# A change to a kernel

A Trainium2 kernel in raw Bass. Each change is traced through the code before it is run; then its result is given, and at the end why.

## The inputs

The reference program's inputs, by name, type and shape:

~~~text
x: float32 [8, 512, 256]
condB_zX: float32 [8]
condB_zY: float32 [8]
condB_zR: float32 [8]
itok_B_0_2: int32 [8]
L0_ffn_router_weight: float32 [256, 8]
L0_ffn_gate_up_proj: float32 [8, 256, 512]
L0_ffn_gate_up_proj_bias: float32 [8, 512]
L0_ffn_down_proj: float32 [8, 256, 256]
L0_ffn_down_proj_bias: float32 [8, 256]
L1_cond_W1: float32 [256, 64]
L1_cond_b1: float32 [64]
L1_cond_v: float32 [64]
L1_ffn_kernel: bfloat16 [256, 256]
L1_ffn_input_scale: float32 [1]
L1_ffn_kernel_scale: float32 [1]
L1_ffn_bias: bfloat16 [256]
~~~

## The kernel

This version passes the check below. Parts that the changes do not touch are left out, as marked.

~~~python
from contextlib import ExitStack
import concourse.bass as bass
from concourse import mybir
ALU = mybir.AluOpType
ACT = mybir.ActivationFunctionType
AX = mybir.AxisListType
F32 = mybir.dt.float32
F32R = mybir.dt.float32r
BF16 = mybir.dt.bfloat16
I32 = mybir.dt.int32
U32 = mybir.dt.uint32
P = 128
ALPHA, LIMIT = 1.702, 7.0
NEG = -1.0e30
EXPONENT_BITS = 0x7F800000
FP8_LEAST_NORMAL = 2.0 ** -6
FP8_GRID = 1.5 * 2.0 ** 20
ROW_BIG = 1.0e6
def later(n, s, k, unroll, count):
    if isinstance(n, int) and n == count - 1:
        return None
    return n + 1, (s + 1) % unroll, k + (1 if s == unroll - 1 else 0)
def steps_peeled(eng, count, unroll, step):
    last = count // unroll - 1
    for n in range(2 * unroll):
        step(n, n % unroll, n // unroll)
    with eng.Fori(2, last) as k:
        for s in range(unroll):
            step(k * unroll + s, s, k)
    for s in range(unroll):
        step(last * unroll + s, s, last)
    return last
def ds(i, n=1):
    return bass.ds(i, n)
def wait_count(eng, semaphore, count):
    if not isinstance(count, int) or count > 0:
        eng.wait_ge(semaphore, count)
def wait_alone(eng, semaphore, count, passed, passed_count):
    eng.wait_ge(passed, passed_count)
    eng.wait_ge(semaphore, count)
def steps(eng, count, unroll, step):
    for n in range(2 * unroll):
        step(n, n % unroll, n // unroll)
    with eng.Fori(2, count // unroll) as k:
        for s in range(unroll):
            step(k * unroll + s, s, k)
def earlier(n, s, k, back, unroll):
    if isinstance(n, int) and n < back:
        return None
    return n - back, (s - back) % unroll, k - (1 if s < back else 0)
def adaln_ffn_kernel(nc, x, zx, zy, zr, kinds, router_w, gate_up_w, gate_up_b, down_w, down_b,
                     w1, b1, v, ffn_k, in_scale, k_scale, ffn_b, out):
    B, S, H = x.shape
    E = router_w.shape[1]
    I = down_w.shape[1]
    A = w1.shape[1]
    F = ffn_k.shape[1]
    GU = 2 * I
    TB = S // P
    NT = B * TB
    KH, KI = H // P, I // P
    assert B == E and H == I == F == 256 and TB == 4 and B % 2 == 0
    UNROLL = 4
    MOST = (2 * B * S - E) // P + E
    NB = -(-MOST // UNROLL) * UNROLL
    T = B * S
    GT = 8
    MW = 2 * S - P
    x_v = x.rearrange("b (t p) h -> b p t h", p=P)
    out_v = out.rearrange("b (t p) h -> b p t h", p=P)
    gate_up_v = gate_up_w.rearrange("e (k p) f -> e p k f", p=P)
    down_v = down_w.rearrange("e (k p) h -> e p k h", p=P)
    u_rows = nc.dram_tensor("u_rows", [T, H], F32).ap()
    y_rows = nc.dram_tensor("y_rows", [2 * T, H], F32).ap()
    u_v = u_rows.rearrange("(b t p) h -> b p t h", p=P, t=TB)
    y_v = y_rows.rearrange("(c b t p) h -> c b p t h", p=P, t=TB, b=B)
    score_rows = nc.dram_tensor("score_rows", [B, S], F32).ap()
    max_rows = nc.dram_tensor("max_rows", [B, S], F32).ap()
    with ExitStack() as ctx:
        def sem(name):
            return ctx.enter_context(nc.semaphore(name))
        def memory(scope):
            return lambda name, shape, dt=F32: scope.enter_context(nc.sbuf_tensor(name, shape, dt))
        bank = [ctx.enter_context(nc.psum_tensor(f"bank{i}", [P, 512], F32)) for i in range(8)]
        sb = memory(ctx)
        X = sb("X", [P, NT, H + 1])
        tok_w = sb("tok_w", [P, 2, NT])
        ident = sb("ident", [P, P])
        with ExitStack() as ab:
# ... lines 90 to 92 left out
            dn_hi = sb("dn_hi", [P, E, KI, H], F32R)
            dn_lo = sb("dn_lo", [P, E, KI, H], F32R)
            gu_bias = sb("gu_bias", [2, 2, E, I], F32R)
            dn_bias = sb("dn_bias", [2, E, H], F32R)
            ones2 = sb("ones2", [2, P], F32R)
# ... lines 98 to 100 left out
            with ExitStack() as a:
                sb = memory(a)
                x_hi = sb("x_hi", [P, 2, TB, H], F32R)
                x_lo = sb("x_lo", [P, 2, TB, H], F32R)
                flow = sb("flow", [P, 2, TB, H])
                pair = sb("pair", [P, TB, H])
                uT = sb("uT", [P, KH, S])
                raw_gu = sb("raw_gu", [P, KH, GU])
                raw_dn = sb("raw_dn", [P, KI, H])
                raw_gb = sb("raw_gb", [P, E * GU // P])
                raw_db = sb("raw_db", [P, E * H // P])
                flat_gb = sb("flat_gb", [P, 2, E * GU // P], F32R)
                flat_db = sb("flat_db", [P, 2, E * H // P], F32R)
                diff_f = uT[:].rearrange("p k s -> p (k s)")[:, 0:5 * P].rearrange("p (m c) -> p m c", c=P)
                diff = sb("diff", [P, 5, P], F32R)
                above = sb("above", [P, P], BF16)
                ones_b = sb("ones_b", [P, P], BF16)
                zs = sb("zs", [P, 5, B])
                router_sb = sb("router_sb", [P, KH, E])
                logits = sb("logits", [P, TB, E])
                best = sb("best", [P, TB, 8])
                best_i = sb("best_i", [P, TB, 8], U32)
                top = sb("top", [P, NT, 2])
                top_i = sb("top_i", [P, NT, 2])
                expert_f = sb("expert_f", [P, E])
                pick = sb("pick", [P, 2, E, NT])
                picked = sb("picked", [P, E, NT], BF16)
                follow = sb("follow", [P, E, NT])
                totals = sb("totals", [P, E, NT])
                upto = sb("upto", [P, E, NT])
                ends = sb("ends", [P, 6, E])
                ends_i = sb("ends_i", [P, 2, E], I32)
                slot_i = sb("slot_i", [P, 3, 2, NT], I32)
                slot_q = sb("slot_q", [P, 2, NT])
                slot_b = sb("slot_b", [P, 2, NT])
                column_i = sb("column_i", [P, P], I32)
# ... lines 137 to 139 left out
                is_b_of = flow_row[:, 0:2 * GT * NB].bitcast(BF16).rearrange(
                    "p (d g v n) -> p d g v n", d=2, g=GT, v=2)
                is_b = flow_row[:, 2 * GT * NB:3 * GT * NB].bitcast(BF16).rearrange(
                    "p (d g n) -> p d g n", d=2, g=GT)
                tile_no = sb("tile_no", [P, 2 * NT], BF16)
                row_one = sb("row_one", [P, 1])
                pair_no = sb("pair_no", [P, 4, NB])
                row_i = sb("row_i", [P, 1], I32)
                row_f = sb("row_f", [P, 1])
                slot_f = sb("slot_f", [P, 2, NT])
                odds = sb("odds", [P, 3, NT])
                blk_i = sb("blk_i", [1, NB], I32)
                blk_f = sb("blk_f", [1, NB])
# ... lines 153 to 167 left out
        sb = memory(ctx)
# ... lines 169 to 208 left out
        pool_const = sem("pool_const")
        diff_step = sem("diff_step")
        z_loaded = sem("z_loaded")
        router_loaded = sem("router_loaded")
        z_step = sem("z_step")
        x_loaded = [sem(f"x_loaded{i}") for i in range(2)]
        w_loaded = sem("w_loaded")
        matrix_ready = sem("matrix_ready")
        x_hi_ready = sem("x_hi_ready")
        x_lo_ready = sem("x_lo_ready")
        flow_ready = sem("flow_ready")
        lap_ready = sem("lap_ready")
        pair_ready = sem("pair_ready")
# ... lines 222 to 226 left out
        logits_psum = sem("logits_psum")
        logits_ready = sem("logits_ready")
        best_step = sem("best_step")
        index_step = sem("index_step")
        top_ready = sem("top_ready")
        hi_ready = sem("hi_ready")
        raw_used = sem("raw_used")
        bias_loaded = sem("bias_loaded")
        bias_step = sem("bias_step")
        bias_placed = sem("bias_placed")
        route_step = sem("route_step")
        picked_ready = sem("picked_ready")
        ranks_ready = sem("ranks_ready")
# ... lines 240 to 300 left out
        ZX, ZY, ZR, ZRN, SLOPE = range(5)
# ... lines 302 to 304 left out
        rank_bank = bank[7][:, 0:E * NT].rearrange("p (e t) -> p e t", t=NT)
        total_bank = bank[1][:, 0:E * NT].rearrange("p (e t) -> p e t", t=NT)
        turn_bank = bank[0][:, 0:2 * NB].rearrange("p (v n) -> p v n", v=2)
        W_DMAS, BIAS_DMAS, PLACE_DMAS = 2, 2, 6
        MIDDLE, FIRST, LAST, BEFORE, AFTER = range(5)
        N_CONST_A = 9
        DIFF_STEPS = 14
        N_Z = 9
        C_DMAS = 9
        GROUPS = 2 * NT // GT
        block = ctx.enter_context(nc.Block())
        @block.sync
        def _(sp):
            for i, z in enumerate((zx, zy, zr)):
                sp.dma_start(zs[:, i, :], z.partition_broadcast(P)).then_inc(z_loaded, 16)
            sp.dma_start(router_sb[:], router_w.rearrange("(k p) e -> p k e", p=P)).then_inc(router_loaded, 16)
            sp.dma_start(raw_gb[:], gate_up_b.rearrange("e (a f) -> (e a) f", a=P // E)).then_inc(bias_loaded, 16)
            sp.dma_start(raw_db[:], down_b.rearrange("e (a f) -> (e a) f", a=P // E)).then_inc(bias_loaded, 16)
            def load(n, s, k):
                sp.dma_start(X[:, ds(n * TB, TB), 0:H],
                             x_v[ds(n)].rearrange("b p t h -> (b p) t h")).then_inc(x_loaded[s], 16)
                wait_count(sp, raw_used, 2 * n)
                sp.dma_start(raw_gu[:], gate_up_v[ds(n)].rearrange("e p k f -> (e p) k f")).then_inc(w_loaded, 16)
                sp.dma_start(raw_dn[:], down_v[ds(n)].rearrange("e p k h -> (e p) k h")).then_inc(w_loaded, 16)
            steps(sp, B, 2, load)
            sp.wait_ge(bias_step, 5)
            for half in range(2):
                for two in range(2):
                    part = E * GU // P // 2
                    sp.dma_start(gu_bias[half:half + 1, two].bitcast(F32).rearrange("r e i -> r (e i)"),
# ... lines 335 to 338 left out
            for s in range(UNROLL):
                sp.wait_ge(outs_stored[s], 16 * (NB // UNROLL))
            for dst, src in ((w1_sb[:], w1.rearrange("(k p) a -> p k a", p=P)),
                             (b1_sb[:], b1.rearrange("(a o) -> a o", o=1)),
# ... lines 343 to 348 left out
                             (bias_f[:], ffn_b.partition_broadcast(P))):
                sp.dma_start(dst, src).then_inc(c_loaded, 16)
            def load_y(n, s, k):
                wait_count(sp, mixed, n - 1)
                for c in range(2):
                    sp.dma_start(picks[:, s, c], y_v[c, ds(n)].rearrange("b p t h -> (b p) t h")).then_inc(y_loaded[s], 16)
                if (last := earlier(n, s, k, 1, 2)) is not None:
                    keep(*last)
            def keep(n, s, k):
                sp.wait_ge(xT_psum, 2 * n + 2)
                sp.dma_start(X[:, ds(n * TB, TB), 0:H], mix[:, s]).then_inc(mixed_kept[s], 16)
                sp.wait_ge(row_ready, n + 1)
                sp.dma_start(score_rows[ds(n), :], score_row[0:1, s, :]).then_inc(row_stored[s], 16)
            steps(sp, B, 2, load_y)
            keep(B - 1, 1, 0)
            for s in range(2):
                sp.wait_ge(row_stored[s], 16 * (B // 2))
            sp.dma_start(scores[:], score_rows).then_inc(scores_loaded, 16)
            sp.wait_ge(max_ready, 1)
            sp.dma_start(max_rows, row_max[:]).then_inc(max_stored, 16)
            sp.wait_ge(max_stored, 16)
            def spread_max(n, s, k):
                wait_count(sp, expo_ready, TB * (n - 1))
                sp.dma_start(neg_max[:, s, :],
                             max_rows[ds(n), :].rearrange("b s -> (b s)").partition_broadcast(P)).then_inc(max_loaded[s], 16)
            steps(sp, B, 2, spread_max)
        @block.gpsimd
        def _(pool):
            pool.memset(ident[:], 0.0).then_inc(pool_const, 1)
            pool.memset(diff_f, 0.0).then_inc(diff_step, 1)
            pool.memset(ones_b[:], 1.0).then_inc(pool_const, 1)
            pool.iota(column_i[:], [[1, P]], base=0, channel_multiplier=0).then_inc(pool_const, 1)
            pool.iota(slot_i[:, 2], [[NT, 2], [1, NT]], base=0, channel_multiplier=0).then_inc(pool_const, 1)
            pool.iota(row_i[:], [[0, 1]], base=0, channel_multiplier=1).then_inc(pool_const, 1)
            pool.iota(blk_i[:], [[P, NB]], base=0, channel_multiplier=0).then_inc(pool_const, 1)
# ... lines 384 to 402 left out
            def step_a(n, s, k):
                xn = X[:, ds(n * TB, TB), :]
                pool.wait_ge(x_hi_ready, n + 1)
                pool.tensor_tensor(x_lo[:, s], xn[:, :, 0:H], x_hi[:, s].bitcast(F32),
                                   ALU.subtract).then_inc(x_lo_ready, 1)
                wait_count(pool, flow_step, 2 * n)
                pool.tensor_tensor(pair[:, :, 1:H - 1], xn[:, :, 0:H - 2], xn[:, :, 2:H],
                                   ALU.add).then_inc(pair_ready, 1)
                pool.tensor_tensor(pair[:, :, 0:H:H - 1], xn[:, :, 1:H - 1:H - 3], xn[:, :, 1:H - 1:H - 3],
                                   ALU.add).then_inc(pair_ready, 1)
                pool.wait_ge(hi_ready, 2 * n + 2)
                pool.tensor_tensor(dn_lo[:, ds(n)].rearrange("p e k h -> p (e k) h"), raw_dn[:],
                                   dn_hi[:, ds(n)].bitcast(F32).rearrange("p e k h -> p (e k) h"),
                                   ALU.subtract).then_inc(raw_used, 1)
            steps(pool, B, 2, step_a)
            for g in range(GROUPS):
                pool.wait_ge(is_b_ready, 2 * g + 1)
                wait_count(pool, turned, g - 1)
                pool.tensor_tensor(is_b_of[:, g % 2, :, 1, :], is_b[:, g % 2],
                                   tile_no[:, g * GT:(g + 1) * GT].unsqueeze(2).broadcast_to([P, GT, NB]),
                                   ALU.mult).then_inc(is_b_tile, 1)
            pool.wait_ge(slots_ready, 2)
            for s in range(2):
                pool.wait_ge(u_kept[s], 16 * (B // 2))
            AHEAD = 2 * UNROLL
# ... lines 428 to 454 left out
            def step_c(n, s, k):
                if (last := earlier(n, s, k, 1, 2)) is not None:
                    add_bias(*last)
                pool.wait_ge(grid_ready, n + 1)
                pool.tensor_tensor(scaled[:], scaled[:], grid[:], ALU.add).then_inc(lifted, 1)
                pool.wait_ge(lifted, n + 1)
                wait_count(pool, quantT_psum, n)
                pool.tensor_tensor(quant[:], scaled[:], grid[:], ALU.subtract).then_inc(quant_ready, 1)
            def add_bias(n, s, k):
                pool.wait_ge(ffn_ready, 2 * n + 2)
                wait_count(pool, result_ready, n)
                pool.tensor_tensor(ffn_sum[:], ffn[:], bias_f[:].unsqueeze(1).broadcast_to([P, TB, F]),
                                   ALU.add).then_inc(ffn_sum_ready, 1)
# ... lines 468 to 470 left out
        def _(a):
            def step_a(n, s, k):
                a.wait_ge(x_loaded[s], 16 * (k + 1))
                wait_count(a, lap_ready, 2 * (n - 1))
                xn = X[:, ds(n * TB, TB), 0:H]
                a.activation(x_hi[:, s], xn, ACT.Copy).then_inc(x_hi_ready, 1)
                if not (isinstance(n, int) and n < 2):
                    a.wait_ge(u_kept[s], 16 * k)
                    a.wait_ge(uT_psum, 2 * n - 2)
                a.activation(flow[:, s], xn, ACT.Identity, scale=zs[:, ZRN, ds(n)],
                             bias=zs[:, SLOPE, ds(n)]).then_inc(flow_ready, 1)
                a.wait_ge(w_loaded, 16 * W_DMAS * (n + 1))
                a.activation(gu_hi[:, ds(n)].rearrange("p e k (two i) -> p (e k) two i", two=2),
                             raw_gu[:].rearrange("p k (i two) -> p k two i", two=2), ACT.Copy).then_inc(hi_ready, 1)
                a.activation(dn_hi[:, ds(n)].rearrange("p e k h -> p (e k) h"), raw_dn[:],
                             ACT.Copy).then_inc(hi_ready, 1)
                if (last := earlier(n, s, k, 1, 2)) is not None:
                    transposed(*last)
            def transposed(n, s, k):
                a.wait_ge(u_ready, n + 1)
                a.dma_start(u_v[ds(n)].rearrange("b p t h -> (b p) t h"), flow[:, s]).then_inc(u_kept[s], 16)
                wait_count(a, logits_psum, n)
                for half in range(KH):
                    a.wait_ge(uT_psum, 2 * n + half + 1)
                    a.activation(uT[:, half], uT_bank[half][:], ACT.Copy).then_inc(uT_ready, 1)
            a.wait_ge(z_step, 2)
            steps(a, B, 2, step_a)
            transposed(B - 1, 1, 0)
# ... lines 499 to 501 left out
            def rows_rounded(n, s, k):
                d = s % 2
                a.wait_ge(rowT_psum, n + 1)
                a.activation(rowT_hi[:, d], bank[2 + d][:, 0:KH * P].rearrange("p (k n) -> p k n", k=KH),
                             ACT.Copy).then_inc(rowT_hi_ready, 1)
            def step_b(n, s, k):
                if (last := earlier(n, s, k, 2, UNROLL)) is not None:
                    transposed_act(*last)
                if (after := later(n, s, k, UNROLL, NB)) is not None:
                    rows_rounded(*after)
                if (last := earlier(n, s, k, 3, UNROLL)) is not None:
                    finish_down(*last)
                activate(n, s, k)
            def activate(n, s, k):
                a.wait_ge(gate_ready, n + 1)
                a.activation(tanh[:, s % 2], gate[:, s % 2], ACT.Tanh, scale=ALPHA).then_inc(tanh_ready, 1)
            def transposed_act(n, s, k):
                a.wait_ge(actT_psum, n + 1)
                a.activation(actT_hi[:, s % 2],
                             bank[4 + s % 2][:, 0:KI * P].rearrange("p (k n) -> p k n", k=KI),
                             ACT.Copy).then_inc(actT_hi_ready, 1)
            def finish_down(n, s, k):
                a.wait_ge(down_psum, n + 1)
                if not (isinstance(n, int) and n < UNROLL):
                    a.wait_ge(outs_stored[s], 16 * k)
                a.activation(outs[:, s, :], bank[6 + s % 2][:, 0:H], ACT.Copy).then_inc(outs_ready, 1)
            rows_rounded(0, 0, 0)
            K = steps_peeled(a, NB, UNROLL, step_b)
# ... lines 530 to 535 left out
            def scores_of(n, s, k):
                for half in range(KH):
                    a.wait_ge(xT_psum, 2 * n + half + 1)
                    wait_count(a, hidden_psum, n)
                    a.activation(xT[:, half], bank[half][:], ACT.Copy).then_inc(xT_ready, 1)
                a.wait_ge(hidden_psum, n + 1)
                wait_count(a, score_psum, n)
                a.activation(hidden[:], bank[2][0:A, :], ACT.Tanh, bias=b1_sb[:, 0:1]).then_inc(hidden_ready, 1)
            steps(a, B, 2, scores_of)
            def pool_of(n, s, k):
                for l in range(TB):
                    a.wait_ge(expo_ready, TB * n + l + 1)
                    wait_count(a, pool_psum, TB * (n - 1))
                    a.activation(probs[:, s, l], expo[:, l % 2], ACT.Exp,
                                 bias=score_col[:, l, ds(n)]).then_inc(probs_ready, 1)
                if (last := earlier(n, s, k, 1, 2)) is not None:
                    finish(*last)
                if (last := earlier(n, s, k, 2, 2)) is not None:
                    store(*last)
            def finish(n, s, k):
                a.wait_ge(quantT_psum, n + 1)
                wait_count(a, ffn_psum, 2 * n)
                a.activation(quantT[:], bank[4][:].bitcast(BF16).rearrange("p (k n) -> p k n", k=KH),
                             ACT.Copy).then_inc(quantT_ready, 1)
                wait_count(a, ffn_sum_ready, n)
                for g in range(2):
                    a.wait_ge(ffn_psum, 2 * n + g + 1)
                    a.activation(ffn[:, 2 * g:2 * g + 2, :], bank[5 + g][:].rearrange("p (t f) -> p t f", f=F),
                                 ACT.Copy, scale=scales[:, 2:3]).then_inc(ffn_ready, 1)
            def store(n, s, k):
                a.wait_ge(result_ready, n + 1)
                a.dma_start(out_v[ds(n)].rearrange("b p t h -> (b p) t h"), result[:, s]).then_inc(result_stored[s], 16)
# ... lines 568 to 574 left out
        def _(pe):
# ... lines 576 to 594 left out
            def u_transposed(n, s, k):
                pe.wait_ge(u_ready, n + 1)
                wait_count(pe, uT_ready, 2 * n)
                for half in range(KH):
                    for t in range(TB):
                        mm = pe.transpose(uT_bank[half][:, t * P:(t + 1) * P],
                                          flow[:, s, t, half * P:(half + 1) * P], ident[:])
                    mm.then_inc(uT_psum, 1)
            def route(n, s, k):
                wait_count(pe, logits_ready, n)
                pe.wait_ge(uT_ready, 2 * n + 2)
                for t in range(TB):
                    for half in range(KH):
                        mm = pe.matmul(logit_bank[:, t, :], uT[:, half, t * P:(t + 1) * P], router_sb[:, half, :],
                                       start=(half == 0), stop=(half == KH - 1))
                mm.then_inc(logits_psum, 1)
            pe.wait_ge(pool_const, N_CONST_A)
            pe.wait_ge(matrix_ready, 1)
            pe.wait_ge(router_loaded, 16)
            steps(pe, B, 2, step_a)
            route(B - 2, 0, 0)
            u_transposed(B - 1, 1, 0)
            route(B - 1, 1, 0)
            pe.wait_ge(picked_ready, 1)
            pe.matmul(rank_bank, above[:], picked[:], start=True, stop=True)
            pe.matmul(total_bank, ones_b[:], picked[:], start=True, stop=True).then_inc(ranks_ready, 1)
            for g in range(GROUPS):
                pe.wait_ge(is_q_ready, g + 1)
                pe.wait_ge(is_b_ready, 2 * g + 2)
                pe.wait_ge(is_b_tile, g + 1)
                for j in range(GT):
                    mm = pe.matmul(turn_bank, is_q[:, g % 2, j, :], is_b_of[:, g % 2, j],
                                   start=(g == 0 and j == 0), stop=(g == GROUPS - 1 and j == GT - 1))
                mm.then_inc(turned, 1)
            def rows_transposed(n, s, k):
                pe.wait_ge(rows_loaded[s], 16 * (k + 1))
                for half in range(KH):
                    mm = pe.transpose(bank[2 + s % 2][:, half * P:(half + 1) * P],
                                      rows[:, s, half * P:(half + 1) * P], ident[:])
                mm.then_inc(rowT_psum, 1)
            def split_product(acc, hi, lo, w_hi, w_lo, bias, expert, parts):
                pe.matmul(acc, ones2[:], bias, start=True, stop=False)
                for part in range(parts):
                    for left, right in ((hi, w_hi), (lo, w_hi), (hi, w_lo)):
                        mm = pe.matmul(acc, left[:, part, :],
                                       right[:, ds(expert), part, :].rearrange("p e f -> p (e f)"),
                                       start=False, stop=(part == parts - 1 and right is w_lo))
                return mm
            def gate_up(n, s, k, expert):
                d = s % 2
                pe.wait_ge(rowT_lo_ready, n + 1)
                split_product(bank[d][:], rowT_hi[:, d], rowT_lo[:, d], gu_hi, gu_lo,
                              gu_bias[:, :, ds(expert), :].rearrange("r two e i -> r two (e i)"), expert, KH).then_inc(gu_psum, 1)
            def act_transposed(n, s, k):
                d = s % 2
                pe.wait_ge(act_ready, n + 1)
                for half in range(KI):
                    mm = pe.transpose(bank[4 + d][:, half * P:(half + 1) * P],
                                      act[:, d, half * P:(half + 1) * P], ident[:])
                mm.then_inc(actT_psum, 1)
            def down(n, s, k, expert):
                d = s % 2
                pe.wait_ge(actT_lo_ready, n + 1)
                split_product(bank[6 + d][:, 0:H], actT_hi[:, d], actT_lo[:, d], dn_hi, dn_lo,
                              dn_bias[:, ds(expert), :].rearrange("r e h -> r (e h)"), expert, KI).then_inc(down_psum, 1)
            def expert_of(n):
                return pe.value_load(block_expert[0:1, ds(n)], min_val=0, max_val=E - 1)
            def step_b(n, s, k):
                expert = expert_of(n)
                if (last := earlier(n, s, k, 3, UNROLL)) is not None:
                    down(*last, expert_of(last[0]))
                if (last := earlier(n, s, k, 2, UNROLL)) is not None:
                    act_transposed(*last)
                if (after := later(n, s, k, UNROLL, NB)) is not None:
                    rows_transposed(*after)
                gate_up(n, s, k, expert)
# ... lines 671 to 674 left out
            K = steps_peeled(pe, NB, UNROLL, step_b)
# ... lines 676 to 705 left out
            def pool_of(n, s, k):
                pe.wait_ge(probs_ready, TB * (n + 1))
                for j in range(TB):
                    wait_count(pe, pooled_ready, TB * (n - 1) + j + 1)
                    for l in range(TB):
                        mm = pe.matmul(bank[j][:, 0:H + 1], probs[:, s, l, j * P:(j + 1) * P],
                                       X[:, ds(n * TB + l), :].rearrange("p t h -> p (t h)"),
                                       start=(l == 0), stop=(l == TB - 1))
                    mm.then_inc(pool_psum, 1)
                if (last := earlier(n, s, k, 1, 2)) is not None:
                    finish(*last)
# ... lines 717 to 743 left out
        def _(dve):
            dve.wait_ge(z_loaded, 48)
            dve.tensor_scalar(zs[:, ZRN, :], zs[:, ZR, :], -1.0, None, ALU.mult).then_inc(z_step, 1)
            dve.scalar_tensor_tensor(out=zs[:, SLOPE, :], in0=zs[:, ZX, :], scalar=-2.0, in1=zs[:, ZR, :],
                                     op0=ALU.mult, op1=ALU.add).then_inc(z_step, 1)
            dve.wait_ge(pool_const, 6)
            dve.tensor_copy(row_f[:], row_i[:]).then_inc(z_step, 1)
            dve.tensor_copy(expert_f[:], column_i[:, 0:E]).then_inc(z_step, 1)
            dve.tensor_copy(blk_f[:], blk_i[:]).then_inc(z_step, 1)
            dve.wait_ge(z_step, 5)
            dve.tensor_scalar(row_one[:], row_f[:], 1.0, None, ALU.add).then_inc(z_step, 1)
            dve.tensor_copy(column[:], column_i[:]).then_inc(z_step, 1)
            dve.tensor_copy(tile_no[:], slot_i[:, 2].rearrange("p c t -> p (c t)")).then_inc(z_step, 1)
            dve.memset(follow[:], 1.0).then_inc(z_step, 1)
            dve.wait_ge(z_step, N_Z)
            dve.memset(follow[:, :, 0:1], 0.0).then_inc(z_step, 1)
            dve.memset(ones2[:].bitcast(F32), 1.0).then_inc(z_step, 1)
            dve.wait_ge(z_step, N_Z + 2)
            dve.wait_ge(diff_step, DIFF_STEPS)
            dve.tensor_copy(diff[:], diff_f).then_inc(matrix_ready, 1)
            dve.wait_ge(pool_const, N_CONST_A)
            dve.wait_ge(bias_loaded, 16 * BIAS_DMAS)
            dve.tensor_scalar(raw_gb[:, 1:E * GU // P:2], raw_gb[:, 1:E * GU // P:2], 1.0, None,
                              ALU.add).then_inc(bias_step, 1)
# ... lines 768 to 772 left out
            dve.tensor_tensor(flat_db[:, 1, :], raw_db[:], flat_db[:, 0, :].bitcast(F32),
                              ALU.subtract).then_inc(bias_step, 1)
            dve.wait_ge(bias_step, 4)
            dve.tensor_tensor(flat(1), mixed_gb, flat(0).bitcast(F32), ALU.subtract).then_inc(bias_step, 1)
            def step_a(n, s, k):
                u = flow[:, s]
                dve.wait_ge(flow_ready, n + 1)
                dve.tensor_tensor(u, u, X[:, ds(n * TB, TB), 0:H], ALU.mult).then_inc(flow_step, 1)
                dve.wait_ge(pair_ready, 2 * n + 2)
                dve.wait_ge(flow_step, 2 * n + 1)
# ... lines 783 to 787 left out
                    ug = u[:, 2 * g:2 * g + 2, :]
                    op = dve.scalar_tensor_tensor(out=ug, in0=lap[s][g][:].rearrange("p (t h) -> p t h", h=H),
                                                  scalar=zs[:, ZY, ds(n)], in1=ug, op0=ALU.mult, op1=ALU.add)
                op.then_inc(u_ready, 1)
                dve.wait_ge(hi_ready, 2 * n + 2)
                dve.tensor_tensor(gu_lo[:, ds(n)].rearrange("p e k (two i) -> p (e k) two i", two=2),
                                  raw_gu[:].rearrange("p k (i two) -> p k two i", two=2),
                                  gu_hi[:, ds(n)].bitcast(F32).rearrange("p e k (two i) -> p (e k) two i", two=2),
                                  ALU.subtract).then_inc(raw_used, 1)
                if (last := earlier(n, s, k, 2, 2)) is not None:
                    best_two(*last)
            def best_two(n, s, k):
                dve.wait_ge(logits_psum, n + 1)
                dve.tensor_copy(logits[:], logit_bank).then_inc(logits_ready, 1)
                wait_alone(dve, logits_ready, n + 1, z_step, N_Z)
                for t in range(TB):
                    op = dve.max(best[:, t], logits[:, t])
                op.then_inc(best_step, 1)
                wait_alone(dve, best_step, n + 1, z_step, N_Z)
                for t in range(TB):
                    op = dve.max_index(best_i[:, t], best[:, t], logits[:, t])
                op.then_inc(index_step, 1)
                dve.wait_ge(index_step, n + 1)
                dve.tensor_copy(top[:, ds(n * TB, TB), :], best[:, :, 0:2]).then_inc(top_ready, 1)
                dve.tensor_copy(top_i[:, ds(n * TB, TB), :], best_i[:, :, 0:2]).then_inc(top_ready, 1)
            K = steps_peeled(dve, B, 2, step_a)
            best_two(B - 2, 0, K)
            best_two(B - 1, 1, K)
            done = [0]
            def then(instruction):
                done[0] += 1
                instruction.then_inc(route_step, 1)
                dve.wait_ge(route_step, done[0])
            dve.wait_ge(top_ready, 2 * B)
            dve.tensor_tensor(odds[:, 0], top[:, :, 1], top[:, :, 0], ALU.subtract).then_inc(gap_ready, 1)
            for c in range(2):
                op = dve.tensor_tensor(pick[:, c], expert_f[:].unsqueeze(2).broadcast_to([P, E, NT]),
                                       top_i[:, :, c].unsqueeze(1).broadcast_to([P, E, NT]), ALU.is_equal)
            then(op)
            dve.tensor_tensor(picked[:], pick[:, 0], pick[:, 1], ALU.add).then_inc(picked_ready, 1)
            dve.wait_ge(ranks_ready, 1)
            then(dve.tensor_copy(totals[:], total_bank))
            flat = lambda m: m[:].rearrange("p e t -> p (e t)")
            then(dve.tensor_tensor_scan(flat(upto), flat(follow), flat(totals), 0.0, ALU.mult, ALU.add))
            COUNT, PADDED, END, FILLED, ONE = range(5)
            ends_of = lambda i: ends[:, i, :]
            dve.tensor_copy(ends_of(COUNT), upto[:, :, NT - 1])
            then(dve.memset(ends_of(ONE), 1.0))
            then(dve.tensor_scalar(ends_i[:, 0, :], ends_of(COUNT), float(P - 1), None, ALU.add))
            then(dve.tensor_scalar(ends_i[:, 1, :], ends_i[:, 0, :], 7, 7, ALU.logical_shift_right,
                                   ALU.logical_shift_left))
            then(dve.tensor_copy(ends_of(PADDED), ends_i[:, 1, :]))
            then(dve.tensor_tensor_scan(ends_of(END), ends_of(ONE), ends_of(PADDED), 0.0, ALU.mult, ALU.add))
            then(dve.tensor_tensor(ends_of(PADDED), ends_of(END), ends_of(PADDED), ALU.subtract))
            then(dve.tensor_tensor(ends_of(FILLED), ends_of(PADDED), ends_of(COUNT), ALU.add))
            then(dve.tensor_tensor(upto[:], upto[:], totals[:], ALU.subtract))
            then(dve.tensor_tensor(upto[:], upto[:], rank_bank, ALU.add))
            then(dve.tensor_tensor(upto[:], upto[:], ends_of(PADDED).unsqueeze(2).broadcast_to([P, E, NT]),
                                   ALU.add))
            for c in range(2):
                op = dve.tensor_tensor(pick[:, c], pick[:, c], upto[:], ALU.mult)
            then(op)
            for c in range(2):
                op = dve.tensor_reduce(slot_f[:, c, :], pick[:, c].rearrange("p e t -> p t e"), AX.X, ALU.add)
            then(op)
            then(dve.tensor_copy(slot_i[:, 0], slot_f[:]))
            dve.tensor_scalar(slot_i[:, 1], slot_i[:, 0], P - 1, None, ALU.bitwise_and)
# ... lines 855 to 860 left out
            for g in range(GROUPS):
# ... lines 862 to 870 left out
                dve.tensor_scalar(is_b_of[:, d, :, 0, :], is_b[:, d], row_one[:, 0:1], None,
                                  ALU.mult).then_inc(is_b_ready, 1)
            then(dve.tensor_tensor(blk_past, blk_f[:].unsqueeze(2).broadcast_to([1, NB, E]),
                                   ends[0:1, END, :].unsqueeze(1).broadcast_to([1, NB, E]), ALU.is_ge))
            then(dve.tensor_reduce(blk_e[:], blk_past, AX.X, ALU.add))
            dve.tensor_scalar(block_expert[:], blk_e[:], float(E - 1), None, ALU.min).then_inc(experts_ready, 1)
            NUMBER, OUTSIDE, SECOND, ROW = range(4)
# ... lines 878 to 887 left out
            then(dve.scalar_tensor_tensor(out=pair_no[:, ROW], in0=pair_no[:, NUMBER], scalar=-1.0,
                                          in1=pair_no[:, SECOND], op0=ALU.add, op1=ALU.add))
            dve.tensor_scalar(slot_src[:], pair_no[:, ROW], 0.0, None, ALU.max).then_inc(slots_ready, 1)
            dve.wait_ge(odds_ready, 1)
            then(dve.tensor_scalar(odds[:, 2], odds[:, 1], 1.0, None, ALU.add))
            then(dve.reciprocal(tok_w[:, 0, :], odds[:, 2]))
            then(dve.tensor_tensor(tok_w[:, 1, :], odds[:, 1], tok_w[:, 0, :], ALU.mult))
            def rows_low(n, s, k):
                d = s % 2
                dve.wait_ge(rowT_hi_ready, n + 1)
                dve.tensor_tensor(rowT_lo[:, d], bank[2 + d][:, 0:KH * P].rearrange("p (k n) -> p k n", k=KH),
                                  rowT_hi[:, d].bitcast(F32), ALU.subtract).then_inc(rowT_lo_ready, 1)
            def step_b(n, s, k):
                if (last := earlier(n, s, k, 2, UNROLL)) is not None:
                    act_low(*last)
                if (after := later(n, s, k, UNROLL, NB)) is not None:
                    rows_low(*after)
                if (last := earlier(n, s, k, 1, UNROLL)) is not None:
                    activated(*last)
                clip(n, s, k)
            def clip(n, s, k):
                d = s % 2
                dve.wait_ge(gu_psum, n + 1)
                dve.tensor_scalar(gate[:, d], bank[d][:, 0:I], LIMIT, 0.5, ALU.min,
                                  ALU.mult).then_inc(gate_ready, 1)
                dve.tensor_scalar(up[:, d], bank[d][:, I:GU], LIMIT + 1.0, 1.0 - LIMIT, ALU.min,
                                  ALU.max).then_inc(up_ready, 1)
                dve.wait_ge(up_ready, n + 1)
                dve.tensor_tensor(glu[:, d], gate[:, d], up[:, d], ALU.mult).then_inc(glu_ready, 1)
            def activated(n, s, k):
                d = s % 2
                dve.wait_ge(tanh_ready, n + 1)
                dve.wait_ge(glu_ready, n + 1)
                dve.scalar_tensor_tensor(out=act[:, d], in0=tanh[:, d], scalar=1.0, in1=glu[:, d],
                                         op0=ALU.add, op1=ALU.mult).then_inc(act_ready, 1)
            def act_low(n, s, k):
                d = s % 2
                dve.wait_ge(actT_hi_ready, n + 1)
                dve.tensor_tensor(actT_lo[:, d], bank[4 + d][:, 0:KI * P].rearrange("p (k n) -> p k n", k=KI),
                                  actT_hi[:, d].bitcast(F32), ALU.subtract).then_inc(actT_lo_ready, 1)
            rows_low(0, 0, 0)
            K = steps_peeled(dve, NB, UNROLL, step_b)
# ... lines 930 to 933 left out
            def table(instruction):
                tdone[0] += 1
                instruction.then_inc(table_step, 1)
                dve.wait_ge(table_step, tdone[0])
# ... lines 938 to 979 left out
            def copy_scores(n, s, k):
                dve.wait_ge(score_psum, n + 1)
                if not (isinstance(n, int) and n < 2):
                    dve.wait_ge(row_stored[s], 16 * k)
                dve.tensor_copy(score_row[:, s, :], bank[3][0:1, :]).then_inc(row_ready, 1)
                dve.tensor_copy(score_col[:, :, ds(n)].rearrange("p t n -> p (t n)"),
                                bank[4][:, 0:TB]).then_inc(col_ready, 1)
# ... lines 987 to 989 left out
            def stat(instruction):
                mdone[0] += 1
                instruction.then_inc(max_step, 1)
                dve.wait_ge(max_step, mdone[0])
            dve.wait_ge(scores_loaded, 16)
            LOWEST = -3.0e38
# ... lines 996 to 1007 left out
            def exponents(n, s, k):
                kind = dve.value_load(kind_row_i[0:1, 1, ds(n)], min_val=0, max_val=2)
                dve.wait_ge(max_loaded[s], 16 * (k + 1))
                for l in range(TB):
                    lo = S - P - P * l
                    wait_count(dve, probs_ready, TB * n + l - 1)
                    dve.tensor_tensor(expo[:, l % 2], neg_max[:, s, :],
                                      masks[:, ds(kind), lo:lo + S].rearrange("p m s -> p (m s)"),
                                      ALU.add).then_inc(expo_ready, 1)
# ... lines 1017 to 1038 left out
            def add_up(n, s, k):
                dve.wait_ge(ffn_sum_ready, n + 1)
                if not (isinstance(n, int) and n < 2):
                    dve.wait_ge(result_stored[s], 16 * k)
                dve.tensor_tensor(result[:, s], X[:, ds(n * TB, TB), 0:H], ffn_sum[:],
                                  ALU.add).then_inc(result_ready, 1)
# ... lines 1045 to 1047 left out
_INS = ["x", "condB_zX", "condB_zY", "condB_zR", "itok_B_0_2", "L0_ffn_router_weight", "L0_ffn_gate_up_proj",
        "L0_ffn_gate_up_proj_bias", "L0_ffn_down_proj", "L0_ffn_down_proj_bias", "L1_cond_W1", "L1_cond_b1",
        "L1_cond_v", "L1_ffn_kernel", "L1_ffn_input_scale", "L1_ffn_kernel_scale", "L1_ffn_bias"]
def kernel(**inputs):
# ... lines 1052 to 1056 left out
    for name in _INS:
        a = np.ascontiguousarray(inputs[name])
        arrays[f"in_{name}"] = a
        args.append(nc.dram_tensor(f"in_{name}", a.shape, mybir.dt.from_np(a.dtype), kind="ExternalInput").ap())
    args.append(nc.dram_tensor("out_0", inputs["x"].shape, F32, kind="ExternalOutput").ap())
# ... lines 1062 to 1065 left out
~~~

## The check

Each version is built for the chip and then run in the instruction-level simulator with its race detector on. The run must end, and the outputs must be finite and agree with the reference within bounds. A version can fail by a data race, a semaphore race, a deadlock, NaN or inf, wrong values, a read of memory that it has not written, or a refusal by the build. The simulator fills memory that was never written with NaN and refuses most reads of bytes that still belong to an earlier tile. The race detector takes semaphore waits and drains, with what follows from them, as order. Queue order serves between TensorE's matmuls and transposes, except in the row-tile case below; on another engine it does not order a compute instruction's write after an earlier compute instruction's read, whatever the distance. It also counts as data races, when nothing orders them, two engines on one PSUM bank and 32-partition quadrant, reads included; two matmuls from different row tiles of one tiling mode into one bank and quadrant; and two Pool instructions in which different Q7 cores both read or both write the same 16 partitions, the cores being counted from each operand's start partition. A wait on an engine's compute instruction covers its earlier compute instructions. Most reads of SBUF or PSUM bytes last written under another tensor's name are refused, padding included.

## Change 1, to the kernel above

~~~diff
--- before.py
+++ after.py
@@ -105,8 +105,8 @@
                 flow = sb("flow", [P, 2, TB, H])
                 pair = sb("pair", [P, TB, H])
                 uT = sb("uT", [P, KH, S])
-                raw_gu = sb("raw_gu", [P, KH, GU])
-                raw_dn = sb("raw_dn", [P, KI, H])
+                raw_gu = sb("raw_gu", [P, 2, KH, GU])
+                raw_dn = sb("raw_dn", [P, 2, KI, H])
                 raw_gb = sb("raw_gb", [P, E * GU // P])
                 raw_db = sb("raw_db", [P, E * H // P])
                 flat_gb = sb("flat_gb", [P, 2, E * GU // P], F32R)
@@ -123,11 +123,12 @@
                 top = sb("top", [P, NT, 2])
                 top_i = sb("top_i", [P, NT, 2])
                 expert_f = sb("expert_f", [P, E])
-                pick = sb("pick", [P, 2, E, NT])
-                picked = sb("picked", [P, E, NT], BF16)
-                follow = sb("follow", [P, E, NT])
-                totals = sb("totals", [P, E, NT])
-                upto = sb("upto", [P, E, NT])
+                raw_row, NE = raw_gu[:].rearrange("p s k f -> p (s k f)"), E * NT
+                part = lambda i, n: raw_row[:, i * NE:(i + n) * NE]
+                pick = part(0, 2).rearrange("p (c e t) -> p c e t", c=2, e=E)
+                follow, totals, upto = (part(i, 1).rearrange("p (e t) -> p e t", e=E) for i in (2, 3, 4))
+                picked = part(5, 1).bitcast(BF16)[:, 0:NE].rearrange("p (e t) -> p e t", e=E)
+                pair_no = raw_row[:, 6 * NE:6 * NE + 4 * NB].rearrange("p (v n) -> p v n", v=4)
                 ends = sb("ends", [P, 6, E])
                 ends_i = sb("ends_i", [P, 2, E], I32)
                 slot_i = sb("slot_i", [P, 3, 2, NT], I32)
@@ -143,7 +144,6 @@
                     "p (d g n) -> p d g n", d=2, g=GT)
                 tile_no = sb("tile_no", [P, 2 * NT], BF16)
                 row_one = sb("row_one", [P, 1])
-                pair_no = sb("pair_no", [P, 4, NB])
                 row_i = sb("row_i", [P, 1], I32)
                 row_f = sb("row_f", [P, 1])
                 slot_f = sb("slot_f", [P, 2, NT])
@@ -212,7 +212,7 @@
         router_loaded = sem("router_loaded")
         z_step = sem("z_step")
         x_loaded = [sem(f"x_loaded{i}") for i in range(2)]
-        w_loaded = sem("w_loaded")
+        w_loaded = [sem(f"w_loaded{i}") for i in range(2)]
         matrix_ready = sem("matrix_ready")
         x_hi_ready = sem("x_hi_ready")
         x_lo_ready = sem("x_lo_ready")
@@ -230,7 +230,8 @@
         index_step = sem("index_step")
         top_ready = sem("top_ready")
         hi_ready = sem("hi_ready")
-        raw_used = sem("raw_used")
+        gu_used = sem("gu_used")
+        dn_used = sem("dn_used")
         bias_loaded = sem("bias_loaded")
         bias_step = sem("bias_step")
         bias_placed = sem("bias_placed")
@@ -321,11 +322,13 @@
             sp.dma_start(raw_gb[:], gate_up_b.rearrange("e (a f) -> (e a) f", a=P // E)).then_inc(bias_loaded, 16)
             sp.dma_start(raw_db[:], down_b.rearrange("e (a f) -> (e a) f", a=P // E)).then_inc(bias_loaded, 16)
             def load(n, s, k):
+                wait_count(sp, x_hi_ready, n - 1)
                 sp.dma_start(X[:, ds(n * TB, TB), 0:H],
                              x_v[ds(n)].rearrange("b p t h -> (b p) t h")).then_inc(x_loaded[s], 16)
-                wait_count(sp, raw_used, 2 * n)
-                sp.dma_start(raw_gu[:], gate_up_v[ds(n)].rearrange("e p k f -> (e p) k f")).then_inc(w_loaded, 16)
-                sp.dma_start(raw_dn[:], down_v[ds(n)].rearrange("e p k h -> (e p) k h")).then_inc(w_loaded, 16)
+                wait_count(sp, gu_used, n - 1)
+                sp.dma_start(raw_gu[:, s], gate_up_v[ds(n)].rearrange("e p k f -> (e p) k f")).then_inc(w_loaded[s], 16)
+                wait_count(sp, dn_used, n - 1)
+                sp.dma_start(raw_dn[:, s], down_v[ds(n)].rearrange("e p k h -> (e p) k h")).then_inc(w_loaded[s], 16)
             steps(sp, B, 2, load)
             sp.wait_ge(bias_step, 5)
             for half in range(2):
@@ -411,9 +414,9 @@
                 pool.tensor_tensor(pair[:, :, 0:H:H - 1], xn[:, :, 1:H - 1:H - 3], xn[:, :, 1:H - 1:H - 3],
                                    ALU.add).then_inc(pair_ready, 1)
                 pool.wait_ge(hi_ready, 2 * n + 2)
-                pool.tensor_tensor(dn_lo[:, ds(n)].rearrange("p e k h -> p (e k) h"), raw_dn[:],
+                pool.tensor_tensor(dn_lo[:, ds(n)].rearrange("p e k h -> p (e k) h"), raw_dn[:, s],
                                    dn_hi[:, ds(n)].bitcast(F32).rearrange("p e k h -> p (e k) h"),
-                                   ALU.subtract).then_inc(raw_used, 1)
+                                   ALU.subtract).then_inc(dn_used, 1)
             steps(pool, B, 2, step_a)
             for g in range(GROUPS):
                 pool.wait_ge(is_b_ready, 2 * g + 1)
@@ -479,10 +482,10 @@
                     a.wait_ge(uT_psum, 2 * n - 2)
                 a.activation(flow[:, s], xn, ACT.Identity, scale=zs[:, ZRN, ds(n)],
                              bias=zs[:, SLOPE, ds(n)]).then_inc(flow_ready, 1)
-                a.wait_ge(w_loaded, 16 * W_DMAS * (n + 1))
+                a.wait_ge(w_loaded[s], 16 * W_DMAS * (k + 1))
                 a.activation(gu_hi[:, ds(n)].rearrange("p e k (two i) -> p (e k) two i", two=2),
-                             raw_gu[:].rearrange("p k (i two) -> p k two i", two=2), ACT.Copy).then_inc(hi_ready, 1)
-                a.activation(dn_hi[:, ds(n)].rearrange("p e k h -> p (e k) h"), raw_dn[:],
+                             raw_gu[:, s].rearrange("p k (i two) -> p k two i", two=2), ACT.Copy).then_inc(hi_ready, 1)
+                a.activation(dn_hi[:, ds(n)].rearrange("p e k h -> p (e k) h"), raw_dn[:, s],
                              ACT.Copy).then_inc(hi_ready, 1)
                 if (last := earlier(n, s, k, 1, 2)) is not None:
                     transposed(*last)
@@ -616,8 +619,8 @@
             u_transposed(B - 1, 1, 0)
             route(B - 1, 1, 0)
             pe.wait_ge(picked_ready, 1)
-            pe.matmul(rank_bank, above[:], picked[:], start=True, stop=True)
-            pe.matmul(total_bank, ones_b[:], picked[:], start=True, stop=True).then_inc(ranks_ready, 1)
+            pe.matmul(rank_bank, above[:], picked, start=True, stop=True)
+            pe.matmul(total_bank, ones_b[:], picked, start=True, stop=True).then_inc(ranks_ready, 1)
             for g in range(GROUPS):
                 pe.wait_ge(is_q_ready, g + 1)
                 pe.wait_ge(is_b_ready, 2 * g + 2)
@@ -754,11 +757,8 @@
             dve.tensor_scalar(row_one[:], row_f[:], 1.0, None, ALU.add).then_inc(z_step, 1)
             dve.tensor_copy(column[:], column_i[:]).then_inc(z_step, 1)
             dve.tensor_copy(tile_no[:], slot_i[:, 2].rearrange("p c t -> p (c t)")).then_inc(z_step, 1)
-            dve.memset(follow[:], 1.0).then_inc(z_step, 1)
+            dve.memset(ones2[:].bitcast(F32), 1.0).then_inc(z_step, 1)
             dve.wait_ge(z_step, N_Z)
-            dve.memset(follow[:, :, 0:1], 0.0).then_inc(z_step, 1)
-            dve.memset(ones2[:].bitcast(F32), 1.0).then_inc(z_step, 1)
-            dve.wait_ge(z_step, N_Z + 2)
             dve.wait_ge(diff_step, DIFF_STEPS)
             dve.tensor_copy(diff[:], diff_f).then_inc(matrix_ready, 1)
             dve.wait_ge(pool_const, N_CONST_A)
@@ -791,9 +791,9 @@
                 op.then_inc(u_ready, 1)
                 dve.wait_ge(hi_ready, 2 * n + 2)
                 dve.tensor_tensor(gu_lo[:, ds(n)].rearrange("p e k (two i) -> p (e k) two i", two=2),
-                                  raw_gu[:].rearrange("p k (i two) -> p k two i", two=2),
+                                  raw_gu[:, s].rearrange("p k (i two) -> p k two i", two=2),
                                   gu_hi[:, ds(n)].bitcast(F32).rearrange("p e k (two i) -> p (e k) two i", two=2),
-                                  ALU.subtract).then_inc(raw_used, 1)
+                                  ALU.subtract).then_inc(gu_used, 1)
                 if (last := earlier(n, s, k, 2, 2)) is not None:
                     best_two(*last)
             def best_two(n, s, k):
@@ -819,14 +819,17 @@
                 instruction.then_inc(route_step, 1)
                 dve.wait_ge(route_step, done[0])
             dve.wait_ge(top_ready, 2 * B)
+            dve.wait_ge(gu_used, B)
+            dve.memset(follow[:, :, 0:1], 0.0)
+            dve.memset(follow[:, :, 1:NT], 1.0)
             dve.tensor_tensor(odds[:, 0], top[:, :, 1], top[:, :, 0], ALU.subtract).then_inc(gap_ready, 1)
             for c in range(2):
                 op = dve.tensor_tensor(pick[:, c], expert_f[:].unsqueeze(2).broadcast_to([P, E, NT]),
                                        top_i[:, :, c].unsqueeze(1).broadcast_to([P, E, NT]), ALU.is_equal)
             then(op)
-            dve.tensor_tensor(picked[:], pick[:, 0], pick[:, 1], ALU.add).then_inc(picked_ready, 1)
+            dve.tensor_tensor(picked, pick[:, 0], pick[:, 1], ALU.add).then_inc(picked_ready, 1)
             dve.wait_ge(ranks_ready, 1)
-            then(dve.tensor_copy(totals[:], total_bank))
+            then(dve.tensor_copy(totals, total_bank))
             flat = lambda m: m[:].rearrange("p e t -> p (e t)")
             then(dve.tensor_tensor_scan(flat(upto), flat(follow), flat(totals), 0.0, ALU.mult, ALU.add))
             COUNT, PADDED, END, FILLED, ONE = range(5)
@@ -840,12 +843,12 @@
             then(dve.tensor_tensor_scan(ends_of(END), ends_of(ONE), ends_of(PADDED), 0.0, ALU.mult, ALU.add))
             then(dve.tensor_tensor(ends_of(PADDED), ends_of(END), ends_of(PADDED), ALU.subtract))
             then(dve.tensor_tensor(ends_of(FILLED), ends_of(PADDED), ends_of(COUNT), ALU.add))
-            then(dve.tensor_tensor(upto[:], upto[:], totals[:], ALU.subtract))
-            then(dve.tensor_tensor(upto[:], upto[:], rank_bank, ALU.add))
-            then(dve.tensor_tensor(upto[:], upto[:], ends_of(PADDED).unsqueeze(2).broadcast_to([P, E, NT]),
+            then(dve.tensor_tensor(upto, upto, totals, ALU.subtract))
+            then(dve.tensor_tensor(upto, upto, rank_bank, ALU.add))
+            then(dve.tensor_tensor(upto, upto, ends_of(PADDED).unsqueeze(2).broadcast_to([P, E, NT]),
                                    ALU.add))
             for c in range(2):
-                op = dve.tensor_tensor(pick[:, c], pick[:, c], upto[:], ALU.mult)
+                op = dve.tensor_tensor(pick[:, c], pick[:, c], upto, ALU.mult)
             then(op)
             for c in range(2):
                 op = dve.tensor_reduce(slot_f[:, c, :], pick[:, c].rearrange("p e t -> p t e"), AX.X, ALU.add)
~~~

### Trace

1. The diff, in order.
   - `raw_gu` and `raw_dn` gain a two-slot dimension.
   - `pick`, `follow`, `totals`, `upto`, `picked` and `pair_no` become views of `raw_gu`; their tensors go.
   - `w_loaded` becomes two semaphores; `raw_used` splits into `gu_used` and `dn_used`.
   - SP `load` waits on `x_hi_ready`, `gu_used` and `dn_used`, each at n-1.
   - Pool, ACT and DVE index raw slot `s` and use the new semaphores.
   - PE takes `picked` as a view.
   - In the DVE prologue the `follow` memsets and the wait N_Z + 2 go, and the `ones2` memset takes the ninth `z_step` place.
   - DVE routing adds `dve.wait_ge(gu_used, B)` and two `follow` memsets, and drops some `[:]`.

2. Sizes. `raw_gb` has P partitions with `a=P // E`, so E divides 128. E*NT = 4E² must fit the 512 fp32 columns of a bank, which bounds E by 11. The eight-wide `best` from E logits points to E = 8. Then NT = 32, NE = 256, MOST = (8192-8)//128 + 8 = 71 and NB = 72. `raw_row` has 2*2*512 = 2048 floats. The views are `pick` 0..511, `follow` 512..767, `totals` 768..1023, `upto` 1024..1279, `picked` within 1280..1535 and `pair_no` 1536..1823. They are disjoint and all fit. `picked` takes 256 of the 512 bf16 values in its part.

3. Space. Raw buffers grow by 4096 + 2048 = 6144 bytes. The removed tensors are 2048 + 512 + 3*1024 + 1152 = 6784 bytes. The scope shrinks by 640 bytes before padding, so no new space pressure arises.

4. Can a weight DMA overwrite a slot still being read? Trips 0 and 1 wait for nothing and fill slots 0 and 1. Trip 2 waits `gu_used` >= 1, DVE's `gu_lo` of trip 0. DVE had waited `hi_ready` >= 2, so both ACT copies of trip 0 are complete too. `raw_dn` slot 0 also waits `dn_used` >= 1, Pool's read. Trip 5 waits for 4, covering trip 3, same slot 1. Trip 7 waits for 6, covering trip 5. Every reader of the slot is covered by two separate counts.

5. Can `w_loaded[s]` be met by different increments? The target is 32(k+1). For n = 2, s = 0 it is 64: two DMAs of trip 0 and two of trip 2, all needed. Trip 4's first DMA follows `gu_used` >= 3, hence `hi_ready` >= 6, hence ACT has passed the wait for 64. Increments of a later load cannot stand in. Both DMAs of one trip are wanted in full, so their mutual order is immaterial.

6. Does `x_loaded[s]` lose its order with `raw_used` gone? X load n used to follow the raw wait of trip n-1. It now waits `x_hi_ready` >= n-1. For n = 2 that is 1: ACT finished `x_hi` of trip 0, after its wait `x_loaded[0]` >= 16. For n = 7 it is 6, trip 5's activation, after `x_loaded[1]` >= 48. The increment for 64 is therefore ordered after that wait. X slices themselves differ per n.

7. Could SP now stall for ever? Trip n needs only work of trip n-2, whose inputs SP loaded earlier. At n = 2 the DVE work of trip 0 needs flow, pair, lap and hi of trip 0. PE's step_a is left out, but the printed waits on trip 0 name no load of trip 2. The `dn_used` wait sits after the gu load of the same trip; Pool's trip n-2 needs neither. SP proceeds to `bias_step` >= 5, raised by DVE before its loop.

8. `z_step`. The increments are 2, then `row_f`, `expert_f`, `blk_f` giving 5, then `row_one`, `column`, `tile_no`, `ones2` giving 9. N_Z = 9, so the wait is reachable, and `best_two`'s `wait_alone` still uses 9. The removed wait for 11 covered the second `follow` memset and `ones2`. `ones2` now lies under the wait for 9, which precedes `matrix_ready`, which PE waits for before any matmul. `ones2` has its own bytes.

9. First write under the views. After the loop DVE waits `gu_used` >= 8, so all its own reads of both slots are complete. ACT's reads are covered by `hi_ready` >= 16 inside trip 7. The DMA writes are covered through ACT's `w_loaded` waits. Pool and PE do not read `raw_gu` in printed lines. The memsets and `pick` writes are thus ordered after every loader and reader.

10. `follow` memsets carry no increment. Are they visible to the scan? They write columns 0 and 1..31, which are disjoint, so their mutual order does not matter. `then(op)` after `pick` raises `route_step` and waits; a wait on a later DVE instruction covers the earlier ones. The scan comes after that and after `then(totals)`. Values are 0 at t = 0 and 1 elsewhere, as before.

11. `picked`. Both `pick` halves are written before `then(op)`'s wait. DVE writes `picked` with an fp32 to bf16 cast into SBUF, raises `picked_ready`, and PE waits for 1. The moving operand is 256 contiguous bf16 columns, and the PSUM output is 1 KiB in one bank. `totals` and `upto` writes do not touch floats 1280..1535. All these bytes are written under `raw_gu`'s own name, so no foreign-name read occurs.

12. Do the view forms work? `flat` applies `m[:]` to a view and merges e and t with steps 32 and 1, which is contiguous. Partial indexing of a view already occurs in `is_b[:, g % 2]`. `part` is rebound in SP and PE functions only as a local. The generator for three views is consumed immediately.

13. Later reuse of the scope's bytes. The late reader of `raw_gu` is now the `pair_no` chain. Its last printed read is the `slot_src` instruction, which raises `slots_ready`; Pool waits 2 before the row phase. DVE's own phase B writes come after its `then` waits. On DVE, after `slots_ready` only `odds` of the scope is still used, far above the first 45056 bytes of the scope and shifted by some hundreds of bytes. Phase B's allocations are left out, so an exact overlap cannot be drawn; the printed buffers of that phase look smaller than that offset.

14. `pair_no` is filled in left-out DVE lines after the turns, long after `gu_used` >= 8, and `turn_bank` is unaffected. Its index form `pair_no[:, ROW]` is valid on the view. Left-out lines might name `raw_used`, which cannot be seen.

15. Weighing. No printed line yields a fault. The riskiest new access is the overlay of routing data on `raw_gu`, closed by `dve.wait_ge(gu_used, B)` together with the in-loop `hi_ready` wait. The X load is closed by `wait_count(sp, x_hi_ready, n - 1)`. The remaining risk is in the shifted phase B overlay. The forecast is a pass.

Verdict before the run: it passes the check (chance of passing: 86 in 100).

### Result

The version passed the check.

## Why change 1 passed

A near version failed with a semaphore race:

~~~text
SemaphoreRace: Activation (I-1166) waits for semaphore $105 x_loaded0 >= 16, which can be met by SP (I-58) (incremented it to 16) and also by SP (I-64) (incremented it to 32): on hardware the wait may pass after either.
~~~

From that version to this one:

~~~diff
--- before.py
+++ after.py
@@ -231,5 +231,6 @@
         top_ready = sem("top_ready")
         hi_ready = sem("hi_ready")
-        raw_used = sem("raw_used")
+        gu_used = sem("gu_used")
+        dn_used = sem("dn_used")
         bias_loaded = sem("bias_loaded")
         bias_step = sem("bias_step")
@@ -322,8 +323,10 @@
             sp.dma_start(raw_db[:], down_b.rearrange("e (a f) -> (e a) f", a=P // E)).then_inc(bias_loaded, 16)
             def load(n, s, k):
+                wait_count(sp, x_hi_ready, n - 1)
                 sp.dma_start(X[:, ds(n * TB, TB), 0:H],
                              x_v[ds(n)].rearrange("b p t h -> (b p) t h")).then_inc(x_loaded[s], 16)
-                wait_count(sp, raw_used, 2 * (n - 1))
+                wait_count(sp, gu_used, n - 1)
                 sp.dma_start(raw_gu[:, s], gate_up_v[ds(n)].rearrange("e p k f -> (e p) k f")).then_inc(w_loaded[s], 16)
+                wait_count(sp, dn_used, n - 1)
                 sp.dma_start(raw_dn[:, s], down_v[ds(n)].rearrange("e p k h -> (e p) k h")).then_inc(w_loaded[s], 16)
             steps(sp, B, 2, load)
@@ -414,5 +417,5 @@
                 pool.tensor_tensor(dn_lo[:, ds(n)].rearrange("p e k h -> p (e k) h"), raw_dn[:, s],
                                    dn_hi[:, ds(n)].bitcast(F32).rearrange("p e k h -> p (e k) h"),
-                                   ALU.subtract).then_inc(raw_used, 1)
+                                   ALU.subtract).then_inc(dn_used, 1)
             steps(pool, B, 2, step_a)
             for g in range(GROUPS):
@@ -791,5 +794,5 @@
                                   raw_gu[:, s].rearrange("p k (i two) -> p k two i", two=2),
                                   gu_hi[:, ds(n)].bitcast(F32).rearrange("p e k (two i) -> p (e k) two i", two=2),
-                                  ALU.subtract).then_inc(raw_used, 1)
+                                  ALU.subtract).then_inc(gu_used, 1)
                 if (last := earlier(n, s, k, 2, 2)) is not None:
                     best_two(*last)
@@ -817,5 +820,5 @@
                 dve.wait_ge(route_step, done[0])
             dve.wait_ge(top_ready, 2 * B)
-            dve.wait_ge(raw_used, 2 * B)
+            dve.wait_ge(gu_used, B)
             dve.memset(follow[:, :, 0:1], 0.0)
             dve.memset(follow[:, :, 1:NT], 1.0)
~~~

The likeliest break was the X load. It used to follow `wait_count(sp, raw_used, 2 * n)` of the trip before. With two raw slots, trip 1 no longer waits on weight use, so that wait stops protecting trip 2's X load.

The near version shows this. Its trip 1 waits for `raw_used` at 2 * (1 - 1) = 0, which is no wait. Trip 2's X load comes before its own raw wait, so nothing makes SP wait for ACT to consume `x_loaded[0]` >= 16. The message names that wait, met by I-58 (to 16) or I-64 (to 32). These are likely the X loads of trips 0 and 2.

`wait_count(sp, x_hi_ready, n - 1)` closes it. Trip 2 needs `x_hi_ready` >= 1, raised by an activation behind ACT's wait for 16. The rule, that a wait must not be open to different increments, comes from the check and the message.

The split counts close a second gap (not run alone). A summed `raw_used` >= 2 could come from Pool's trips 0 and 1 while DVE's trip 0 still reads `raw_gu`. Separate `gu_used` and `dn_used` exclude that. For the overlay, `dve.wait_ge(gu_used, B)` puts DVE's routing writes after all use of `raw_gu`, the only buffer under the views; Pool's reads of `raw_dn` are not covered by it and need not be.

The trace in hindsight. The forecast was right. Step 6 decided it: it saw that the X load had lost its order with `raw_used` and derived the new one, 1 at n = 2 and 6 at n = 7, both correct on recount. Step 4 covers the slot reuse through two separate counts, and step 9 covers the overlay's first writes. Step 13 partly rested on left-out lines and a guess about the sizes of phase B buffers; step 14 left open a stray `raw_used`, and step 7 the unseen PE `step_a`. The pass settles these three for the checker only; a run on the chip is not run.

To carry over. When a load buffer goes from one slot to two, check each other DMA on the same queue that relied on the old, tighter wait, and check that its semaphore target of 16 cannot be met by the load two trips later.
